# Separate software pipeline for the last image's second pass, reusing PSUM banks and staging buffers that the first pass no longer needs

A Trainium2 kernel in raw Bass, reviewed for correctness before it was run.

## The reference

~~~python
import numpy as np
import jax
import jax.numpy as jnp
def _softmax(x, axis=-1):
    return jax.nn.softmax(x, axis=axis)
def _gelu(x):
    return jax.nn.gelu(x, approximate=True)
def _silu(x):
    return jax.nn.silu(x)
def _sigmoid(x):
    return jax.nn.sigmoid(x)
def _layernorm(x, axis=-1, eps=1e-5):
    m = jnp.mean(x, axis=axis, keepdims=True)
    v = jnp.var(x, axis=axis, keepdims=True)
    return (x - m) / jnp.sqrt(v + eps)
def _scatter_add(tgt, idx, src, axis=0):
    return tgt.at[idx].add(src)
def _segment_sum(src, seg, n):
    return jax.ops.segment_sum(src, seg, n)
kernel_name = 'mk_conv_seq_d1_conv_nchw256_db4037'
def setup_inputs(seed: int = 0):
    np.random.seed(seed)
    _w = jnp.asarray
    def _rec_inputs():
        import jax
        import jax.numpy as jnp
        _gk = jax.random.key(seed)
        x = -7.109e-05 + 0.9999 * jax.random.normal(jax.random.fold_in(_gk, 1), (16, 256, 128, 128), jnp.float32)
        return x
    x = _rec_inputs()
    def _L0_conv_setup():
        import jax, jax.numpy as jnp
        import numpy as np
        EPS = 1e-12
        NUM_CLASSES = 80
        def _l2_normalize(x, axis):
            n = jnp.sqrt(jnp.sum(x * x, axis=axis, keepdims=True))
            return x / jnp.maximum(n, EPS)
        key = jax.random.key(seed)
        k1, k2, k3, k4 = jax.random.split(key, 4)
        B, C, H, W = (16, 256, 128, 128)
        N = NUM_CLASSES
        features = jax.random.normal(k1, (B, C, H, W), dtype=jnp.float32)
        centroids = jax.random.normal(k2, (N, C), dtype=jnp.float32)
        fc_w = jax.random.normal(k3, (C, C, 1, 1), dtype=jnp.float32) * 0.02
        fc_b = jax.random.normal(k4, (C,), dtype=jnp.float32) * 0.01
        return {'features': features, 'centroids': centroids, 'fc_w': fc_w, 'fc_b': fc_b}
    _L0_conv_all = _L0_conv_setup()
    _L0_conv_in = {k: v for k, v in _L0_conv_all.items() if k in ('centroids', 'fc_w', 'fc_b', )}
    del _L0_conv_all
    return {
        "x": x,
        "L0_conv_centroids": _L0_conv_in["centroids"],
        "L0_conv_fc_w": _L0_conv_in["fc_w"],
        "L0_conv_fc_b": _L0_conv_in["fc_b"],
    }
def reference(x, L0_conv_centroids, L0_conv_fc_w, L0_conv_fc_b):
    import jax
    import jax.numpy as jnp
    def _L0_conv_ref(features, centroids, fc_w, fc_b):
        import jax, jax.numpy as jnp
        import numpy as np
        EPS = 1e-12
        NUM_CLASSES = 80
        def _l2_normalize(x, axis):
            n = jnp.sqrt(jnp.sum(x * x, axis=axis, keepdims=True))
            return x / jnp.maximum(n, EPS)
        N = centroids.shape[0]
        sim = jnp.einsum('bchw,nc->bnhw', _l2_normalize(features, axis=1), _l2_normalize(centroids, axis=1))
        idx = jnp.argmax(sim, axis=1)
        mask = jax.nn.one_hot(idx, N, axis=1, dtype=features.dtype)
        sum_x = jnp.einsum('bnhw,bchw->bnc', mask, features)
        count = jnp.sum(mask, axis=(2, 3))[:, :, None]
        cent = sum_x / jnp.maximum(count, 1.0)
        delta = jnp.einsum('bnhw,bnc->bchw', mask, cent) - features
        alpha = jnp.exp(-jnp.mean(jnp.square(delta), axis=1, keepdims=True))
        x = features + alpha * delta
        out = jnp.einsum('bchw,oc->bohw', x, fc_w[:, :, 0, 0]) + fc_b[None, :, None, None]
        return jax.nn.relu(out)
    def _gn(v, G=32, eps=1e-5):
        B_, C_, H_, W_ = v.shape
        g = v.reshape(B_, G, C_ // G, H_, W_)
        m = jnp.mean(g, axis=(2, 3, 4), keepdims=True)
        s = jnp.var(g, axis=(2, 3, 4), keepdims=True)
        return ((g - m) / jnp.sqrt(s + eps)).reshape(v.shape)
    def _ln_c(v, eps=1e-6):
        m = jnp.mean(v, axis=1, keepdims=True)
        s = jnp.var(v, axis=1, keepdims=True)
        return (v - m) / jnp.sqrt(s + eps)
    def _ln_t(v, eps=1e-5):
        m = jnp.mean(v, axis=-1, keepdims=True)
        s = jnp.var(v, axis=-1, keepdims=True)
        return (v - m) / jnp.sqrt(s + eps)
    def _to_tokens(v):
        B_, C_, H_, W_ = v.shape
        return v.reshape(B_, C_, H_ * W_).transpose(0, 2, 1)
    def _from_tokens(t, like):
        B_, C_, H_, W_ = like.shape
        return t.transpose(0, 2, 1).reshape(B_, C_, H_, W_)
    x = _L0_conv_ref(x, L0_conv_centroids, L0_conv_fc_w, L0_conv_fc_b)
    return x
_drawn_inputs = setup_inputs
def setup_inputs(seed=0):
    import zlib
    import numpy as np
    out = dict(_drawn_inputs(seed))
    spreads = {}
    factors = {}
    for name, (base, spread) in spreads.items():
        noise = np.random.default_rng([zlib.crc32(name.encode()), seed]).standard_normal(out[name].shape)
        drawn = base * np.exp(spread * noise) if base else spread * noise
        out[name] = jnp.asarray(drawn.astype(out[name].dtype))
    for name, factor in factors.items():
        out[name] = (out[name] * factor).astype(out[name].dtype)
    return out
~~~

## The kernel before

This version passed the check below.

~~~python
from contextlib import ExitStack
import concourse.bass as bass
from concourse import mybir
FP32 = mybir.dt.float32
FP32R = mybir.dt.float32r
BF16 = mybir.dt.bfloat16
I32 = mybir.dt.int32
ALU = mybir.AluOpType
ACT = mybir.ActivationFunctionType
AX_X = mybir.AxisListType.X
EPS = 1e-12
def centre_smoothing_conv_kernel(nc, x, centroids, fc_w, fc_b, out):
    B, C, H, W = x.shape
    N = centroids.shape[0]
    O = fc_w.shape[0]
    P = 128
    KC = C // P
    OC = O // P
    PIX = 512
    T = PIX // P
    BLOCKS = H * W // PIX
    U = 4
    GROUPS = BLOCKS // U
    CX = C + 2
    x_v = x.rearrange("b (k p) h w -> b p k (h w)", p=P)
    out_v = out.rearrange("b (k p) h w -> b p k (h w)", p=P)
    ctx = ExitStack()
    with ctx:
        def sb(name, shape, dt=FP32):
            return ctx.enter_context(nc.sbuf_tensor(name, shape, dt))
        def pb(name, shape, dt=FP32):
            return ctx.enter_context(nc.psum_tensor(name, shape, dt))
        def sem(name):
            return ctx.enter_context(nc.semaphore(name))
        image = sb("image", [P, BLOCKS, KC, PIX])
        stage = sb("stage", [P, U, KC, PIX])
        ranks = sb("ranks", [P, BLOCKS, T])
        x_hi = sb("x_hi", [P, 2, T, CX], FP32R)
        x_lo = sb("x_lo", [P, 2, T, C], FP32R)
        mask = sb("mask", [P, 2, T, N], FP32R)
        mask16 = sb("mask16", [P, T, N], BF16)
        tied = sb("tied", [P, T, N], BF16)
        rank = tied
        order = sb("order", [P, T, N], BF16)
        best = sb("best", [P, T])
        best_rank = sb("best_rank", [P, T])
        mask_t = sb("mask_t", [N, PIX], FP32R)
        delta = sb("delta", [P, KC, PIX])
        square = sb("square", [P, KC, PIX])
        sq_sum = square[:, 0]
        alpha = square[:, 1]
        moved = sb("moved", [P, KC, PIX])
        moved_hi = sb("moved_hi", [P, KC, PIX], FP32R)
        moved_lo = sb("moved_lo", [P, KC, PIX], FP32R)
        result = sb("result", [P, 2, OC, PIX])
        centre = square[0:N, 0, 0:C]
        centre_hi = sb("centre_hi", [N, C], FP32R)
        centre_lo = sb("centre_lo", [N, C], FP32R)
        count = sb("count", [N, 2])
        class_t = sb("class_t", [P, KC, N])
        w_hi = sb("w_hi", [P, KC, O], FP32R)
        w_lo = sb("w_lo", [P, KC, O], FP32R)
        bias = sb("bias", [P, OC])
        zeros = sb("zeros", [P, CX], BF16)
        ones = sb("ones", [P, P])
        ident = sb("ident", [P, P])
        ident16 = sb("ident16", [P, P], BF16)
        norm = sb("norm", [N, 6])
        cent_in = moved[0:N, 1, 0:C]
        cent_sq = square[0:N, 0, 0:C]
        w_in = delta[:, :, 0:C]
        order_i = moved[:, 0, 0:T * N].bitcast(I32)
        sim_ps = pb("sim_ps", [P, T, N])
        xt_ps = [pb(f"xt_ps{n}", [P, T // 2, C]) for n in range(2)]
        sum_ps = pb("sum_ps", [N, CX])
        centre_ps = [pb(f"centre_ps{n}", [P, PIX]) for n in range(KC)]
        dist_ps = centre_ps[0]
        conv_ps = [pb(f"conv_ps{n}", [P, PIX]) for n in range(OC)]
        mt_ps = conv_ps[1][:, 0:PIX // 2].bitcast(BF16)
        s_const = sem("s_const")
        s_in = sem("s_in")
        s_setup_act = sem("s_setup_act")
        s_setup_dve = sem("s_setup_dve")
        s_setup_pe = sem("s_setup_pe")
        s_load = [sem(f"s_load{n}") for n in range(U)]
        s_copy = [sem(f"s_copy{n}") for n in range(U)]
        s_store = [sem(f"s_store{n}") for n in range(2)]
        s_sim = sem("s_sim")
        s_xt = sem("s_xt")
        s_best = sem("s_best")
        s_kept = sem("s_kept")
        s_mask = sem("s_mask")
        s_mask16 = sem("s_mask16")
        s_hi = sem("s_hi")
        s_lo = sem("s_lo")
        s_sum = sem("s_sum")
        s_cchain = sem("s_cchain")
        s_centre = sem("s_centre")
        s_mt = sem("s_mt")
        s_mtc = sem("s_mtc")
        s_cpix = sem("s_cpix")
        s_delta = sem("s_delta")
        s_square = sem("s_square")
        s_sqsum = sem("s_sqsum")
        s_dist = sem("s_dist")
        s_alpha = sem("s_alpha")
        s_scaled = sem("s_scaled")
        s_scaled1 = sem("s_scaled1")
        s_moved = sem("s_moved")
        s_moved_hi = sem("s_moved_hi")
        s_moved_lo = sem("s_moved_lo")
        s_conv = sem("s_conv")
        s_result = sem("s_result")
        block = ctx.enter_context(nc.Block())
        def rounds(eng, group, finish):
            def rest_of_round(b1, b2):
                with eng.Fori(1, GROUPS) as j:
                    group(b1, b2, j, False, False)
                finish(b1, b2)
            group(0, None, 0, True, False)
            rest_of_round(0, None)
            group(1, 0, 0, True, False)
            rest_of_round(1, 0)
            with eng.Fori(2, B) as b:
                group(b, b - 1, 0, True, True)
                rest_of_round(b, b - 1)
            group(None, B - 1, 0, True, True)
            rest_of_round(None, B - 1)
        def start(eng, *counters):
            for counter in counters:
                eng.sem_inc(counter, 1)
        def done(n):
            return n + 1
        def landed(n):
            return (n + 1) * 16
        def nth(b, j, u):
            return b * BLOCKS + j * U + u
        def place(j, u):
            return bass.ds(j * U + u, 1)
        @block.sync
        def _(sp):
            for counter in (*s_load, *s_copy, *s_store):
                sp.sem_inc(counter, 16)
            sp.dma_start(cent_in, centroids).then_inc(s_in, 16)
            sp.dma_start(w_in, fc_w.rearrange("(k p) c h w -> p k (c h w)", p=P)).then_inc(s_in, 16)
            sp.dma_start(bias[:, :], fc_b.rearrange("(k p) -> p k", p=P),
                         allow_slow_non_contiguous=True).then_inc(s_in, 16)
            with sp.Fori(0, B) as b:
                with sp.Fori(0, GROUPS) as j:
                    for u in range(U):
                        sp.wait_ge(s_copy[u], landed(b * GROUPS + j))
                        sp.dma_start(stage[:, u], x_v[b, :, :, bass.ds((j * U + u) * PIX, PIX)]
                                     ).then_inc(s_load[u], 16)
        @block.gpsimd
        def _(pool):
            start(pool, s_scaled1, s_moved_lo)
            nc.gpsimd.memset(ident[:, :], 0.0).then_inc(s_const, 1)
            pool.wait_ge(s_const, 1)
            nc.gpsimd.affine_select(out=ident[:, :], in_=ident[:, :], compare_op=ALU.not_equal, fill=1.0, base=0,
                                    pattern=[[-1, P]], channel_multiplier=1).then_inc(s_const, 1)
            nc.gpsimd.iota(order_i, pattern=[[0, T], [-1, N]], base=N,
                           channel_multiplier=0).then_inc(s_const, 1)
            pool.wait_ge(s_const, 3)
            nc.gpsimd.tensor_copy(ident16[:, :], ident[:, :]).then_inc(s_const, 1)
            nc.gpsimd.tensor_copy(order[:, :, :].rearrange("p t n -> p (t n)"), order_i).then_inc(s_const, 1)
            nc.gpsimd.memset(ones[:, :], 1.0).then_inc(s_const, 1)
            nc.gpsimd.memset(zeros[:, :], 0.0).then_inc(s_const, 1)
            nc.gpsimd.memset(x_hi[:, :, :, C:CX].bitcast(FP32), 1.0).then_inc(s_const, 1)
            def move(n):
                pool.wait_ge(s_alpha, done(n + 1))
                nc.gpsimd.tensor_tensor(delta[:, 1], delta[:, 1], alpha, ALU.mult).then_inc(s_scaled1, 1)
                for k in range(KC):
                    pool.wait_ge(s_moved_hi, done(n * KC + k + 1))
                    nc.gpsimd.tensor_tensor(moved_lo[:, k], moved[:, k], moved_hi[:, k].bitcast(FP32),
                                            ALU.subtract).then_inc(s_moved_lo, 1)
            def group(b1, b2, j, first, carried):
                for u in range(U):
                    if b2 is not None and not (first and u == 0):
                        move(nth(b2, j, u) - 1)
            def finish(b1, b2):
                if b2 is not None:
                    move(nth(b2, GROUPS, -1))
            rounds(pool, group, finish)
        @block.scalar
        def _(act):
            start(act, s_hi, s_mtc, s_square, s_alpha, s_moved_hi, s_result)
            act.wait_ge(s_in, 48)
            nc.scalar.activation(cent_sq, cent_in, ACT.Square, accum_out=norm[:, 0:1]).then_inc(s_setup_act, 1)
            act.wait_ge(s_setup_act, 1)
            nc.scalar.activation(norm[:, 1:2], norm[:, 0:1], ACT.Sqrt).then_inc(s_setup_act, 1)
            nc.scalar.activation(norm[:, 4:5], norm[:, 0:1], ACT.Exp, scale=-1.0)
            for k in range(KC):
                act.wait_ge(s_setup_pe, k + 1)
                nc.scalar.activation(w_hi[:, k, :], conv_ps[k][:, 0:O], ACT.Copy).then_inc(s_setup_act, 1)
            def weigh(n):
                act.wait_ge(s_dist, done(n + 1))
                nc.scalar.activation(alpha, dist_ps[:, :], ACT.Exp, scale=-1.0 / C).then_inc(s_alpha, 1)
            def upper(n):
                for k in range(KC):
                    act.wait_ge(s_moved, done(n * KC + k + 1))
                    nc.scalar.activation(moved_hi[:, k], moved[:, k], ACT.Copy).then_inc(s_moved_hi, 1)
            def upper_x(g, u, n):
                act.wait_ge(s_xt, done(2 * g + n + 1))
                nc.scalar.activation(x_hi[:, u % 2, 2 * n:2 * n + 2, 0:C], xt_ps[n][:, :, :], ACT.Copy).then_inc(s_hi, 1)
            def convolved(b2, j, u):
                n = nth(b2, j, u)
                slot = u % 2
                act.wait_ge(s_store[slot], landed(b2 * (BLOCKS // 2) + j * (U // 2) + u // 2))
                for m, o in enumerate(reversed(range(OC))):
                    act.wait_ge(s_conv, done(n * OC + m + 1))
                    nc.scalar.activation(result[:, slot, o], conv_ps[o][:, :], ACT.Relu,
                                         bias=bias[:, o:o + 1]).then_inc(s_result, 1)
                act.wait_ge(s_result, done((n + 1) * OC))
                act.dma_start(out_v[b2, :, :, bass.ds((j * U + u) * PIX, PIX)], result[:, slot]
                              ).then_inc(s_store[slot], 16)
            def keep(j, u):
                act.dma_start(image[:, place(j, u)].rearrange("p a k n -> p (a k n)"),
                              stage[:, u % U].rearrange("p k n -> p (k n)")).then_inc(s_copy[u % U], 16)
            def group(b1, b2, j, first, carried):
                for u in range(U):
                    behind = not (first and u == 0)
                    if b1 is not None:
                        g = nth(b1, j, u)
                    if b2 is None:
                        upper_x(g, u, 0)
                        upper_x(g, u, 1)
                        keep(j, u)
                        continue
                    h = nth(b2, j, u)
                    if behind:
                        weigh(h - 1)
                    act.wait_ge(s_mt, done(h + 1))
                    nc.scalar.activation(mask_t[:, :], mt_ps[0:N, :], ACT.Copy).then_inc(s_mtc, 1)
                    if behind:
                        upper(h - 1)
                    if b1 is not None:
                        upper_x(g, u, 0)
                        upper_x(g, u, 1)
                        if behind:
                            keep(j, u - 1)
                    for k in range(KC):
                        act.wait_ge(s_delta, done(h * KC + k + 1))
                        nc.scalar.activation(square[:, k], delta[:, k], ACT.Square).then_inc(s_square, 1)
                    if behind:
                        convolved(b2, j, u - 1)
                    elif carried:
                        convolved(b2 - 1, GROUPS, -1)
            def finish(b1, b2):
                if b2 is not None:
                    weigh(nth(b2, GROUPS, -1))
                    upper(nth(b2, GROUPS, -1))
                    if b1 is not None:
                        keep(GROUPS, -1)
            rounds(act, group, finish)
            convolved(B - 1, GROUPS, -1)
            for slot in range(2):
                act.wait_ge(s_store[slot], landed(B * BLOCKS // 2))
        @block.vector
        def _(dve):
            start(dve, s_sqsum, s_best, s_kept, s_mask, s_mask16, s_lo, s_cchain, s_centre, s_delta, s_scaled, s_moved)
            squared, root, r, s = (norm[:, n:n + 1] for n in range(4))
            steps = [0]
            def then(ins):
                steps[0] += 1
                ins.then_inc(s_setup_dve, 1)
                dve.wait_ge(s_setup_dve, steps[0])
            dve.wait_ge(s_setup_act, 2)
            then(nc.vector.tensor_scalar(root, root, EPS, None, ALU.max))
            then(nc.vector.reciprocal(r, root))
            then(nc.vector.tensor_tensor(s, squared, r, ALU.mult))
            then(nc.vector.tensor_tensor(s, s, root, ALU.add))
            then(nc.vector.tensor_scalar(s, s, 0.5, EPS, ALU.mult, ALU.max))
            then(nc.vector.reciprocal(r, s))
            then(nc.vector.tensor_scalar(cent_sq, cent_in, r, None, ALU.mult))
            dve.wait_ge(s_setup_pe, KC + 1)
            then(nc.vector.tensor_copy(class_t[:, :, :], sim_ps[:, 0:KC, :]))
            for k in range(KC):
                dve.wait_ge(s_setup_act, 3 + k)
                then(nc.vector.tensor_tensor(w_lo[:, k, :], conv_ps[k][:, 0:O], w_hi[:, k, :].bitcast(FP32),
                                             ALU.subtract))
            dve.wait_ge(s_const, 8)
            def per_class(v):
                return v.unsqueeze(2).to_broadcast([P, T, N])
            def move(n, j, u):
                dve.wait_ge(s_alpha, done(n + 1))
                nc.vector.tensor_tensor(delta[:, 0], delta[:, 0], alpha, ALU.mult).then_inc(s_scaled, 1)
                for k, scaled in enumerate((s_scaled, s_scaled1)):
                    dve.wait_ge(scaled, done(n + 1))
                    nc.vector.tensor_tensor(moved[:, k], image[:, place(j, u), k].rearrange("p a n -> p (a n)"),
                                            delta[:, k], ALU.add).then_inc(s_moved, 1)
            def rest_x(g, u, n):
                dve.wait_ge(s_hi, done(2 * g + n + 1))
                nc.vector.tensor_tensor(x_lo[:, u % 2, 2 * n:2 * n + 2, :], xt_ps[n][:, :, :],
                                        x_hi[:, u % 2, 2 * n:2 * n + 2, 0:C].bitcast(FP32),
                                        ALU.subtract).then_inc(s_lo, 1)
            def class_mask(n, at):
                dve.wait_ge(s_kept, done(n + 1))
                nc.vector.tensor_tensor(mask16[:, :, :], order[:, :, :],
                                        per_class(ranks[:, at].rearrange("p a t -> p (a t)")),
                                        ALU.is_equal).then_inc(s_mask16, 1)
            def group(b1, b2, j, first, carried):
                for u in range(U):
                    if b2 is not None:
                        h = nth(b2, j, u)
                        if not (first and u == 0):
                            class_mask(h, place(j, u))
                        if not (first and u == 0):
                            move(h - 1, j, u - 1)
                    if b1 is not None:
                        g = nth(b1, j, u)
                        dve.wait_ge(s_sim, done(g + 1))
                        nc.vector.reduce_max(best[:, :], sim_ps[:, :, :], AX_X).then_inc(s_best, 1)
                    if b2 is not None:
                        dve.wait_ge(s_copy[u], landed(b2 * GROUPS + j + 1))
                        dve.wait_ge(s_moved, done(h * KC))
                        for k in range(KC):
                            dve.wait_ge(s_cpix, done(h * KC + k + 1))
                            nc.vector.tensor_tensor(delta[:, k], centre_ps[k][:, :],
                                                    image[:, place(j, u), k].rearrange("p a n -> p (a n)"),
                                                    ALU.subtract).then_inc(s_delta, 1)
                    if b1 is not None:
                        dve.wait_ge(s_best, done(4 * g + 1))
                        nc.vector.tensor_tensor(tied[:, :, :], sim_ps[:, :, :], per_class(best[:, :]),
                                                ALU.is_equal).then_inc(s_best, 1)
                        rest_x(g, u, 0)
                    if b2 is not None:
                        dve.wait_ge(s_square, done((h + 1) * KC))
                        nc.vector.tensor_tensor(sq_sum, square[:, 0], square[:, 1], ALU.add).then_inc(s_sqsum, 1)
                    if b1 is not None:
                        dve.wait_ge(s_best, done(4 * g + 2))
                        nc.vector.tensor_tensor(rank[:, :, :], tied[:, :, :], order[:, :, :],
                                                ALU.mult).then_inc(s_best, 1)
                        rest_x(g, u, 1)
                        dve.wait_ge(s_best, done(4 * g + 3))
                        dve.wait_ge(s_kept, done(g))
                        nc.vector.reduce_max(best_rank[:, :], rank[:, :, :], AX_X).then_inc(s_best, 1)
                        dve.wait_ge(s_best, done(4 * g + 4))
                        nc.vector.tensor_tensor(mask[:, u % 2], order[:, :, :], per_class(best_rank[:, :]),
                                                ALU.is_equal).then_inc(s_mask, 1)
                        if b2 is not None:
                            dve.wait_ge(s_mask16, done(h + 1))
                        nc.vector.tensor_scalar(ranks[:, place(j, u)].rearrange("p a t -> p (a t)"),
                                                best_rank[:, :], 1.0, None, ALU.mult).then_inc(s_kept, 1)
            def finish(b1, b2):
                if b1 is not None:
                    class_mask(nth(b1, 0, 0), place(0, 0))
                if b2 is not None:
                    move(nth(b2, GROUPS, -1), GROUPS, -1)
                if b1 is None:
                    return
                dve.wait_ge(s_sum, done((b1 + 1) * BLOCKS))
                nc.vector.tensor_scalar(count[:, 0:1], sum_ps[:, C:C + 1], 1.0, None, ALU.max).then_inc(s_cchain, 1)
                dve.wait_ge(s_cchain, done(b1 * 4 + 1))
                nc.vector.reciprocal(count[:, 1:2], count[:, 0:1]).then_inc(s_cchain, 1)
                dve.wait_ge(s_cchain, done(b1 * 4 + 2))
                nc.vector.tensor_scalar(centre, sum_ps[:, 0:C], count[:, 1:2], None,
                                        ALU.mult).then_inc(s_cchain, 1)
                dve.wait_ge(s_cchain, done(b1 * 4 + 3))
                nc.vector.tensor_copy(centre_hi[:, :], centre).then_inc(s_cchain, 1)
                dve.wait_ge(s_cchain, done(b1 * 4 + 4))
                nc.vector.tensor_tensor(centre_lo[:, :], centre, centre_hi[:, :].bitcast(FP32),
                                        ALU.subtract).then_inc(s_centre, 1)
            rounds(dve, group, finish)
        @block.tensor
        def _(pe):
            start(pe, s_sim, s_xt, s_sum, s_mt, s_cpix, s_dist, s_conv)
            pe.wait_ge(s_in, 48)
            pe.wait_ge(s_const, 8)
            for k in range(KC):
                for o in range(OC):
                    last = nc.tensor.transpose(conv_ps[k][:, o * P:(o + 1) * P], w_in[:, o, k * P:(k + 1) * P],
                                               ident[:, :])
                last.then_inc(s_setup_pe, 1)
            pe.wait_ge(s_setup_dve, 7)
            for k in range(KC):
                last = nc.tensor.transpose(sim_ps[:, k, :], cent_sq[:, k * P:(k + 1) * P], ident[0:N, 0:N])
            last.then_inc(s_setup_pe, 1)
            pe.wait_ge(s_setup_act, 4)
            pe.wait_ge(s_setup_dve, 10)
            def convolve(n):
                pe.wait_ge(s_result, done(n * OC))
                for k in range(KC):
                    pe.wait_ge(s_moved_hi, done(n * KC + k + 1))
                    for o in reversed(range(OC)):
                        for w in (w_hi, w_lo):
                            nc.tensor.matmul(conv_ps[o][:, :], w[:, k, o * P:(o + 1) * P], moved_hi[:, k],
                                             start=(k == 0 and w is w_hi), stop=False)
                for k in range(KC):
                    pe.wait_ge(s_moved_lo, done(n * KC + k + 1))
                    for o in reversed(range(OC)):
                        last = nc.tensor.matmul(conv_ps[o][:, :], w_hi[:, k, o * P:(o + 1) * P], moved_lo[:, k],
                                                start=False, stop=(k == KC - 1))
                        if k == KC - 1:
                            last.then_inc(s_conv, 1)
            def distance(n):
                pe.wait_ge(s_sqsum, done(n + 1))
                nc.tensor.matmul(dist_ps[:, :], ones[:, :], sq_sum, start=True, stop=True).then_inc(s_dist, 1)
            def pick_centres(h, b2, wait_centre):
                if wait_centre:
                    pe.wait_ge(s_centre, done(b2 + 1))
                pe.wait_ge(s_mtc, done(h + 1))
                pe.wait_ge(s_alpha, done(h))
                for k in range(KC):
                    nc.tensor.matmul(centre_ps[k][:, :], centre_hi[:, k * P:(k + 1) * P], mask_t[:, :],
                                     start=True, stop=False)
                    nc.tensor.matmul(centre_ps[k][:, :], centre_lo[:, k * P:(k + 1) * P], mask_t[:, :],
                                     start=False, stop=True).then_inc(s_cpix, 1)
            def clear_sums(b1):
                pe.wait_ge(s_centre, done(b1))
                nc.tensor.matmul(sum_ps[:, :], zeros[:, 0:N], zeros[:, :], start=True, stop=False,
                                 skip_group_check=True)
            def add_to_sums(n, u):
                pe.wait_ge(s_mask, done(n + 1))
                pe.wait_ge(s_lo, done(2 * (n + 1)))
                for t in range(T):
                    nc.tensor.matmul(sum_ps[:, :], mask[:, u % 2, t, :], x_hi[:, u % 2, t, :], start=False,
                                     stop=False, skip_group_check=True)
                    last = nc.tensor.matmul(sum_ps[:, 0:C], mask[:, u % 2, t, :], x_lo[:, u % 2, t, :],
                                            start=False, stop=False, skip_group_check=True)
                last.then_inc(s_sum, 1)
            def group(b1, b2, j, first, carried):
                for u in range(U):
                    behind = not (first and u == 0)
                    convolve_behind = behind or carried
                    def products(tiles):
                        for t in tiles:
                            for k in range(KC):
                                last = nc.tensor.matmul(sim_ps[:, t, :], stage[:, u, k, t * P:(t + 1) * P],
                                                        class_t[:, k, :], start=(k == 0), stop=(k == KC - 1))
                        return last
                    if b1 is not None:
                        g = nth(b1, j, u)
                        pe.wait_ge(s_load[u], landed(b1 * GROUPS + j + 1))
                        if behind:
                            pe.wait_ge(s_best, done(4 * g - 2))
                        else:
                            pe.wait_ge(s_mask, done(g))
                        products(range(T // 2))
                    if b2 is not None and behind:
                        distance(nth(b2, j, u) - 1)
                    if b1 is not None:
                        products(range(T // 2, T)).then_inc(s_sim, 1)
                    if b2 is not None:
                        h = nth(b2, j, u)
                        pe.wait_ge(s_result, done((h - 1 if convolve_behind else h) * OC))
                        pe.wait_ge(s_mask16, done(h + 1))
                        for t in range(T):
                            last = nc.tensor.transpose(mt_ps[0:N, t * P:(t + 1) * P], mask16[:, t, :],
                                                       ident16[:, :])
                        last.then_inc(s_mt, 1)
                    if b1 is not None:
                        pe.wait_ge(s_lo, done(2 * g))
                        for t in range(T):
                            for k in range(KC):
                                last = nc.tensor.transpose(xt_ps[t // 2][:, t % 2, k * P:(k + 1) * P],
                                                           stage[:, u, k, t * P:(t + 1) * P], ident[:, :])
                            if t % 2:
                                last.then_inc(s_xt, 1)
                    if b2 is not None:
                        pick_centres(h, b2, not behind)
                    if b1 is not None and behind:
                        if first and u == 1:
                            clear_sums(b1)
                        add_to_sums(g - 1, u - 1)
                    if b2 is not None and convolve_behind:
                        convolve(h - 1)
            def finish(b1, b2):
                if b2 is not None:
                    distance(nth(b2, GROUPS, -1))
                if b1 is not None:
                    add_to_sums(nth(b1, GROUPS, -1), -1)
            rounds(pe, group, finish)
            convolve(B * BLOCKS - 1)
_INS = ["x", "L0_conv_centroids", "L0_conv_fc_w", "L0_conv_fc_b"]
def kernel(**inputs):
    import numpy as _np
    import concourse.bacc as _bacc
    from concourse import mybir as _mybir
    from concourse.bass_utils import run_bass_kernel_spmd as _run
    nc = _bacc.Bacc("TRN2", target_bir_lowering=False, num_devices=1)
    arrays, args = {}, []
    for name in _INS:
        a = _np.ascontiguousarray(inputs[name])
        arrays[f"in_{name}_dram"] = a
        args.append(nc.dram_tensor(f"in_{name}_dram", a.shape, _mybir.dt.from_np(a.dtype), kind="ExternalInput").ap())
    shape = inputs["x"].shape
    out_shape = (shape[0], inputs["L0_conv_fc_w"].shape[0], shape[2], shape[3])
    args.append(nc.dram_tensor("out_0_dram", out_shape, _mybir.dt.float32, kind="ExternalOutput").ap())
    centre_smoothing_conv_kernel(nc, *args)
    r = _run(nc, [arrays], core_ids=[0])
    return r.results[0]["out_0_dram"]
~~~

## The change

The last image has no following image to overlap with, so the general round leaves engines waiting on one another. The change takes that round out of `rounds` and gives every engine its own `step` schedule, in which centre picking, distance, blend and convolution of neighbouring blocks overlap. `stage` becomes two delta and two square buffers, `xt_ps` a second centre pair, the sum bank the distance output and the similarity bank the transposed mask. The shared bodies become helpers that take the buffer as a default argument, and the earlier rounds should behave as before.

~~~diff
--- before.py
+++ after.py
@@ -71,13 +71,19 @@
         w_in = delta[:, :, 0:C]
         order_i = moved[:, 0, 0:T * N].bitcast(I32)
         sim_ps = pb("sim_ps", [P, T, N])
         xt_ps = [pb(f"xt_ps{n}", [P, T // 2, C]) for n in range(2)]
-        sum_ps = pb("sum_ps", [N, CX])
+        sum_bank = pb("sum_bank", [P, PIX])
+        sum_ps = sum_bank[0:N, 0:CX]
         centre_ps = [pb(f"centre_ps{n}", [P, PIX]) for n in range(KC)]
         dist_ps = centre_ps[0]
         conv_ps = [pb(f"conv_ps{n}", [P, PIX]) for n in range(OC)]
         mt_ps = conv_ps[1][:, 0:PIX // 2].bitcast(BF16)
+        delta_last = [stage[:, n] for n in range(2)]
+        square_last = [stage[:, 2 + n] for n in range(2)]
+        centre_last = [centre_ps, xt_ps]
+        dist_last = sum_bank
+        mt_last = sim_ps[:, :, :].rearrange("p t n -> p (t n)")[:, 0:PIX // 2].bitcast(BF16)
         s_const = sem("s_const")
         s_in = sem("s_in")
         s_setup_act = sem("s_setup_act")
         s_setup_dve = sem("s_setup_dve")
@@ -123,10 +129,20 @@
             rest_of_round(1, 0)
             with eng.Fori(2, B) as b:
                 group(b, b - 1, 0, True, True)
                 rest_of_round(b, b - 1)
-            group(None, B - 1, 0, True, True)
-            rest_of_round(None, B - 1)
+        def last_round(eng, step):
+            def group(j, steps):
+                for u in range(steps):
+                    step(j, u)
+            group(0, U)
+            with eng.Fori(1, GROUPS - 1) as j:
+                group(j, U)
+            group(GROUPS - 1, U)
+            group(GROUPS, 2)
+        def there(j, u):
+            return not isinstance(j, int) or 0 <= j * U + u < BLOCKS
+        LAST = (B - 1) * BLOCKS
         def start(eng, *counters):
             for counter in counters:
                 eng.sem_inc(counter, 1)
         def done(n):
@@ -134,8 +150,10 @@
         def landed(n):
             return (n + 1) * 16
         def nth(b, j, u):
             return b * BLOCKS + j * U + u
+        def bank(ps):
+            return ps[:, :] if len(ps.shape) == 2 else ps[:, :, :].rearrange("p t n -> p (t n)")
         def place(j, u):
             return bass.ds(j * U + u, 1)
         @block.sync
         def _(sp):
@@ -165,9 +183,9 @@
             nc.gpsimd.tensor_copy(order[:, :, :].rearrange("p t n -> p (t n)"), order_i).then_inc(s_const, 1)
             nc.gpsimd.memset(ones[:, :], 1.0).then_inc(s_const, 1)
             nc.gpsimd.memset(zeros[:, :], 0.0).then_inc(s_const, 1)
             nc.gpsimd.memset(x_hi[:, :, :, C:CX].bitcast(FP32), 1.0).then_inc(s_const, 1)
-            def move(n):
+            def move(n, delta=delta, alpha=alpha):
                 pool.wait_ge(s_alpha, done(n + 1))
                 nc.gpsimd.tensor_tensor(delta[:, 1], delta[:, 1], alpha, ALU.mult).then_inc(s_scaled1, 1)
                 for k in range(KC):
                     pool.wait_ge(s_moved_hi, done(n * KC + k + 1))
@@ -180,8 +198,12 @@
             def finish(b1, b2):
                 if b2 is not None:
                     move(nth(b2, GROUPS, -1))
             rounds(pool, group, finish)
+            def step(j, u):
+                if there(j, u - 1):
+                    move(LAST + j * U + u - 1, delta_last[(u - 1) % 2], square_last[(u - 1) % 2][:, 1])
+            last_round(pool, step)
         @block.scalar
         def _(act):
             start(act, s_hi, s_mtc, s_square, s_alpha, s_moved_hi, s_result)
             act.wait_ge(s_in, 48)
@@ -191,9 +213,9 @@
             nc.scalar.activation(norm[:, 4:5], norm[:, 0:1], ACT.Exp, scale=-1.0)
             for k in range(KC):
                 act.wait_ge(s_setup_pe, k + 1)
                 nc.scalar.activation(w_hi[:, k, :], conv_ps[k][:, 0:O], ACT.Copy).then_inc(s_setup_act, 1)
-            def weigh(n):
+            def weigh(n, alpha=alpha, dist_ps=dist_ps):
                 act.wait_ge(s_dist, done(n + 1))
                 nc.scalar.activation(alpha, dist_ps[:, :], ACT.Exp, scale=-1.0 / C).then_inc(s_alpha, 1)
             def upper(n):
                 for k in range(KC):
@@ -212,48 +234,66 @@
                                          bias=bias[:, o:o + 1]).then_inc(s_result, 1)
                 act.wait_ge(s_result, done((n + 1) * OC))
                 act.dma_start(out_v[b2, :, :, bass.ds((j * U + u) * PIX, PIX)], result[:, slot]
                               ).then_inc(s_store[slot], 16)
+            def squares(n, delta=delta, square=square):
+                for k in range(KC):
+                    act.wait_ge(s_delta, done(n * KC + k + 1))
+                    nc.scalar.activation(square[:, k], delta[:, k], ACT.Square).then_inc(s_square, 1)
+            def transposed_mask(n, mt_ps=mt_ps):
+                act.wait_ge(s_mt, done(n + 1))
+                nc.scalar.activation(mask_t[:, :], mt_ps[0:N, :], ACT.Copy).then_inc(s_mtc, 1)
             def keep(j, u):
                 act.dma_start(image[:, place(j, u)].rearrange("p a k n -> p (a k n)"),
                               stage[:, u % U].rearrange("p k n -> p (k n)")).then_inc(s_copy[u % U], 16)
             def group(b1, b2, j, first, carried):
                 for u in range(U):
                     behind = not (first and u == 0)
-                    if b1 is not None:
-                        g = nth(b1, j, u)
+                    g = nth(b1, j, u)
                     if b2 is None:
                         upper_x(g, u, 0)
                         upper_x(g, u, 1)
                         keep(j, u)
                         continue
                     h = nth(b2, j, u)
                     if behind:
                         weigh(h - 1)
-                    act.wait_ge(s_mt, done(h + 1))
-                    nc.scalar.activation(mask_t[:, :], mt_ps[0:N, :], ACT.Copy).then_inc(s_mtc, 1)
+                    transposed_mask(h)
                     if behind:
                         upper(h - 1)
-                    if b1 is not None:
-                        upper_x(g, u, 0)
-                        upper_x(g, u, 1)
-                        if behind:
-                            keep(j, u - 1)
-                    for k in range(KC):
-                        act.wait_ge(s_delta, done(h * KC + k + 1))
-                        nc.scalar.activation(square[:, k], delta[:, k], ACT.Square).then_inc(s_square, 1)
+                    upper_x(g, u, 0)
+                    upper_x(g, u, 1)
+                    if behind:
+                        keep(j, u - 1)
+                    squares(h)
                     if behind:
                         convolved(b2, j, u - 1)
                     elif carried:
                         convolved(b2 - 1, GROUPS, -1)
             def finish(b1, b2):
                 if b2 is not None:
                     weigh(nth(b2, GROUPS, -1))
                     upper(nth(b2, GROUPS, -1))
-                    if b1 is not None:
-                        keep(GROUPS, -1)
+                    keep(GROUPS, -1)
             rounds(act, group, finish)
-            convolved(B - 1, GROUPS, -1)
+            def step(j, u):
+                h = LAST + j * U + u
+                if there(j, u + 1):
+                    act.wait_ge(s_cpix, done((h + 1) * KC))
+                    transposed_mask(h + 1, mt_last)
+                if there(j, u):
+                    squares(h, delta_last[u % 2], square_last[u % 2])
+                if there(j, u - 2):
+                    convolved(B - 1, j, u - 2)
+                if there(j, u):
+                    weigh(h, square_last[u % 2][:, 1], dist_last)
+                if there(j, u - 1):
+                    upper(h - 1)
+            transposed_mask(LAST, mt_last)
+            convolved(B - 2, GROUPS, -1)
+            for u in range(2, 4):
+                act.wait_ge(s_copy[u], landed(B * GROUPS))
+            last_round(act, step)
             for slot in range(2):
                 act.wait_ge(s_store[slot], landed(B * BLOCKS // 2))
         @block.vector
         def _(dve):
@@ -280,11 +320,12 @@
                                              ALU.subtract))
             dve.wait_ge(s_const, 8)
             def per_class(v):
                 return v.unsqueeze(2).to_broadcast([P, T, N])
-            def move(n, j, u):
+            def scale(n, delta=delta, alpha=alpha):
                 dve.wait_ge(s_alpha, done(n + 1))
                 nc.vector.tensor_tensor(delta[:, 0], delta[:, 0], alpha, ALU.mult).then_inc(s_scaled, 1)
+            def move(n, j, u, delta=delta):
                 for k, scaled in enumerate((s_scaled, s_scaled1)):
                     dve.wait_ge(scaled, done(n + 1))
                     nc.vector.tensor_tensor(moved[:, k], image[:, place(j, u), k].rearrange("p a n -> p (a n)"),
                                             delta[:, k], ALU.add).then_inc(s_moved, 1)
@@ -292,8 +333,17 @@
                 dve.wait_ge(s_hi, done(2 * g + n + 1))
                 nc.vector.tensor_tensor(x_lo[:, u % 2, 2 * n:2 * n + 2, :], xt_ps[n][:, :, :],
                                         x_hi[:, u % 2, 2 * n:2 * n + 2, 0:C].bitcast(FP32),
                                         ALU.subtract).then_inc(s_lo, 1)
+            def differences(n, j, u, delta=delta, centre_ps=centre_ps):
+                for k in range(KC):
+                    dve.wait_ge(s_cpix, done(n * KC + k + 1))
+                    nc.vector.tensor_tensor(delta[:, k], bank(centre_ps[k]),
+                                            image[:, place(j, u), k].rearrange("p a n -> p (a n)"),
+                                            ALU.subtract).then_inc(s_delta, 1)
+            def sum_squares(n, square=square):
+                dve.wait_ge(s_square, done((n + 1) * KC))
+                nc.vector.tensor_tensor(square[:, 0], square[:, 0], square[:, 1], ALU.add).then_inc(s_sqsum, 1)
             def class_mask(n, at):
                 dve.wait_ge(s_kept, done(n + 1))
                 nc.vector.tensor_tensor(mask16[:, :, :], order[:, :, :],
                                         per_class(ranks[:, at].rearrange("p a t -> p (a t)")),
@@ -303,52 +353,42 @@
                     if b2 is not None:
                         h = nth(b2, j, u)
                         if not (first and u == 0):
                             class_mask(h, place(j, u))
-                        if not (first and u == 0):
+                            scale(h - 1)
                             move(h - 1, j, u - 1)
-                    if b1 is not None:
-                        g = nth(b1, j, u)
-                        dve.wait_ge(s_sim, done(g + 1))
-                        nc.vector.reduce_max(best[:, :], sim_ps[:, :, :], AX_X).then_inc(s_best, 1)
+                    g = nth(b1, j, u)
+                    dve.wait_ge(s_sim, done(g + 1))
+                    nc.vector.reduce_max(best[:, :], sim_ps[:, :, :], AX_X).then_inc(s_best, 1)
                     if b2 is not None:
                         dve.wait_ge(s_copy[u], landed(b2 * GROUPS + j + 1))
                         dve.wait_ge(s_moved, done(h * KC))
-                        for k in range(KC):
-                            dve.wait_ge(s_cpix, done(h * KC + k + 1))
-                            nc.vector.tensor_tensor(delta[:, k], centre_ps[k][:, :],
-                                                    image[:, place(j, u), k].rearrange("p a n -> p (a n)"),
-                                                    ALU.subtract).then_inc(s_delta, 1)
-                    if b1 is not None:
-                        dve.wait_ge(s_best, done(4 * g + 1))
-                        nc.vector.tensor_tensor(tied[:, :, :], sim_ps[:, :, :], per_class(best[:, :]),
-                                                ALU.is_equal).then_inc(s_best, 1)
-                        rest_x(g, u, 0)
+                        differences(h, j, u)
+                    dve.wait_ge(s_best, done(4 * g + 1))
+                    nc.vector.tensor_tensor(tied[:, :, :], sim_ps[:, :, :], per_class(best[:, :]),
+                                            ALU.is_equal).then_inc(s_best, 1)
+                    rest_x(g, u, 0)
                     if b2 is not None:
-                        dve.wait_ge(s_square, done((h + 1) * KC))
-                        nc.vector.tensor_tensor(sq_sum, square[:, 0], square[:, 1], ALU.add).then_inc(s_sqsum, 1)
-                    if b1 is not None:
-                        dve.wait_ge(s_best, done(4 * g + 2))
-                        nc.vector.tensor_tensor(rank[:, :, :], tied[:, :, :], order[:, :, :],
-                                                ALU.mult).then_inc(s_best, 1)
-                        rest_x(g, u, 1)
-                        dve.wait_ge(s_best, done(4 * g + 3))
-                        dve.wait_ge(s_kept, done(g))
-                        nc.vector.reduce_max(best_rank[:, :], rank[:, :, :], AX_X).then_inc(s_best, 1)
-                        dve.wait_ge(s_best, done(4 * g + 4))
-                        nc.vector.tensor_tensor(mask[:, u % 2], order[:, :, :], per_class(best_rank[:, :]),
-                                                ALU.is_equal).then_inc(s_mask, 1)
-                        if b2 is not None:
-                            dve.wait_ge(s_mask16, done(h + 1))
-                        nc.vector.tensor_scalar(ranks[:, place(j, u)].rearrange("p a t -> p (a t)"),
-                                                best_rank[:, :], 1.0, None, ALU.mult).then_inc(s_kept, 1)
+                        sum_squares(h)
+                    dve.wait_ge(s_best, done(4 * g + 2))
+                    nc.vector.tensor_tensor(rank[:, :, :], tied[:, :, :], order[:, :, :],
+                                            ALU.mult).then_inc(s_best, 1)
+                    rest_x(g, u, 1)
+                    dve.wait_ge(s_best, done(4 * g + 3))
+                    dve.wait_ge(s_kept, done(g))
+                    nc.vector.reduce_max(best_rank[:, :], rank[:, :, :], AX_X).then_inc(s_best, 1)
+                    dve.wait_ge(s_best, done(4 * g + 4))
+                    nc.vector.tensor_tensor(mask[:, u % 2], order[:, :, :], per_class(best_rank[:, :]),
+                                            ALU.is_equal).then_inc(s_mask, 1)
+                    if b2 is not None:
+                        dve.wait_ge(s_mask16, done(h + 1))
+                    nc.vector.tensor_scalar(ranks[:, place(j, u)].rearrange("p a t -> p (a t)"),
+                                            best_rank[:, :], 1.0, None, ALU.mult).then_inc(s_kept, 1)
             def finish(b1, b2):
-                if b1 is not None:
-                    class_mask(nth(b1, 0, 0), place(0, 0))
+                class_mask(nth(b1, 0, 0), place(0, 0))
                 if b2 is not None:
+                    scale(nth(b2, GROUPS, -1))
                     move(nth(b2, GROUPS, -1), GROUPS, -1)
-                if b1 is None:
-                    return
                 dve.wait_ge(s_sum, done((b1 + 1) * BLOCKS))
                 nc.vector.tensor_scalar(count[:, 0:1], sum_ps[:, C:C + 1], 1.0, None, ALU.max).then_inc(s_cchain, 1)
                 dve.wait_ge(s_cchain, done(b1 * 4 + 1))
                 nc.vector.reciprocal(count[:, 1:2], count[:, 0:1]).then_inc(s_cchain, 1)
@@ -360,8 +400,28 @@
                 dve.wait_ge(s_cchain, done(b1 * 4 + 4))
                 nc.vector.tensor_tensor(centre_lo[:, :], centre, centre_hi[:, :].bitcast(FP32),
                                         ALU.subtract).then_inc(s_centre, 1)
             rounds(dve, group, finish)
+            def step(j, u):
+                h = LAST + j * U + u
+                if there(j, u):
+                    dve.wait_ge(s_moved, done((h - 1) * KC))
+                    differences(h, j, u, delta_last[u % 2], centre_last[u % 2])
+                if there(j, u - 1):
+                    scale(h - 1, delta_last[(u - 1) % 2], square_last[(u - 1) % 2][:, 1])
+                if there(j, u):
+                    sum_squares(h, square_last[u % 2])
+                if there(j, u - 1):
+                    dve.wait_ge(s_moved_lo, done((h - 1) * KC))
+                    move(h - 1, j, u - 1, delta_last[(u - 1) % 2])
+                if there(j, u + 2):
+                    dve.wait_ge(s_mt, done(h + 2))
+                    class_mask(h + 2, place(j, u + 2))
+            dve.wait_ge(s_mt, done(LAST + 1))
+            class_mask(LAST + 1, place(0, 1))
+            for u in range(U):
+                dve.wait_ge(s_copy[u], landed(B * GROUPS))
+            last_round(dve, step)
         @block.tensor
         def _(pe):
             start(pe, s_sim, s_xt, s_sum, s_mt, s_cpix, s_dist, s_conv)
             pe.wait_ge(s_in, 48)
@@ -391,30 +451,32 @@
                         last = nc.tensor.matmul(conv_ps[o][:, :], w_hi[:, k, o * P:(o + 1) * P], moved_lo[:, k],
                                                 start=False, stop=(k == KC - 1))
                         if k == KC - 1:
                             last.then_inc(s_conv, 1)
-            def distance(n):
+            def distance(n, dist_ps=dist_ps, sq_sum=sq_sum):
                 pe.wait_ge(s_sqsum, done(n + 1))
                 nc.tensor.matmul(dist_ps[:, :], ones[:, :], sq_sum, start=True, stop=True).then_inc(s_dist, 1)
-            def pick_centres(h, b2, wait_centre):
-                if wait_centre:
-                    pe.wait_ge(s_centre, done(b2 + 1))
-                pe.wait_ge(s_mtc, done(h + 1))
-                pe.wait_ge(s_alpha, done(h))
-                for k in range(KC):
-                    nc.tensor.matmul(centre_ps[k][:, :], centre_hi[:, k * P:(k + 1) * P], mask_t[:, :],
+            def transpose_mask(n, mt_ps=mt_ps):
+                pe.wait_ge(s_mask16, done(n + 1))
+                for t in range(T):
+                    last = nc.tensor.transpose(mt_ps[0:N, t * P:(t + 1) * P], mask16[:, t, :], ident16[:, :])
+                last.then_inc(s_mt, 1)
+            def pick_centres(n, centre_ps=centre_ps):
+                pe.wait_ge(s_mtc, done(n + 1))
+                for k in range(KC):
+                    nc.tensor.matmul(bank(centre_ps[k]), centre_hi[:, k * P:(k + 1) * P], mask_t[:, :],
                                      start=True, stop=False)
-                    nc.tensor.matmul(centre_ps[k][:, :], centre_lo[:, k * P:(k + 1) * P], mask_t[:, :],
+                    nc.tensor.matmul(bank(centre_ps[k]), centre_lo[:, k * P:(k + 1) * P], mask_t[:, :],
                                      start=False, stop=True).then_inc(s_cpix, 1)
             def clear_sums(b1):
                 pe.wait_ge(s_centre, done(b1))
-                nc.tensor.matmul(sum_ps[:, :], zeros[:, 0:N], zeros[:, :], start=True, stop=False,
+                nc.tensor.matmul(sum_ps, zeros[:, 0:N], zeros[:, :], start=True, stop=False,
                                  skip_group_check=True)
             def add_to_sums(n, u):
                 pe.wait_ge(s_mask, done(n + 1))
                 pe.wait_ge(s_lo, done(2 * (n + 1)))
                 for t in range(T):
-                    nc.tensor.matmul(sum_ps[:, :], mask[:, u % 2, t, :], x_hi[:, u % 2, t, :], start=False,
+                    nc.tensor.matmul(sum_ps, mask[:, u % 2, t, :], x_hi[:, u % 2, t, :], start=False,
                                      stop=False, skip_group_check=True)
                     last = nc.tensor.matmul(sum_ps[:, 0:C], mask[:, u % 2, t, :], x_lo[:, u % 2, t, :],
                                             start=False, stop=False, skip_group_check=True)
                 last.then_inc(s_sum, 1)
@@ -427,38 +489,34 @@
                             for k in range(KC):
                                 last = nc.tensor.matmul(sim_ps[:, t, :], stage[:, u, k, t * P:(t + 1) * P],
                                                         class_t[:, k, :], start=(k == 0), stop=(k == KC - 1))
                         return last
-                    if b1 is not None:
-                        g = nth(b1, j, u)
-                        pe.wait_ge(s_load[u], landed(b1 * GROUPS + j + 1))
-                        if behind:
-                            pe.wait_ge(s_best, done(4 * g - 2))
-                        else:
-                            pe.wait_ge(s_mask, done(g))
-                        products(range(T // 2))
+                    g = nth(b1, j, u)
+                    pe.wait_ge(s_load[u], landed(b1 * GROUPS + j + 1))
+                    if behind:
+                        pe.wait_ge(s_best, done(4 * g - 2))
+                    else:
+                        pe.wait_ge(s_mask, done(g))
+                    products(range(T // 2))
                     if b2 is not None and behind:
                         distance(nth(b2, j, u) - 1)
-                    if b1 is not None:
-                        products(range(T // 2, T)).then_inc(s_sim, 1)
+                    products(range(T // 2, T)).then_inc(s_sim, 1)
                     if b2 is not None:
                         h = nth(b2, j, u)
                         pe.wait_ge(s_result, done((h - 1 if convolve_behind else h) * OC))
-                        pe.wait_ge(s_mask16, done(h + 1))
-                        for t in range(T):
-                            last = nc.tensor.transpose(mt_ps[0:N, t * P:(t + 1) * P], mask16[:, t, :],
-                                                       ident16[:, :])
-                        last.then_inc(s_mt, 1)
-                    if b1 is not None:
-                        pe.wait_ge(s_lo, done(2 * g))
-                        for t in range(T):
-                            for k in range(KC):
-                                last = nc.tensor.transpose(xt_ps[t // 2][:, t % 2, k * P:(k + 1) * P],
-                                                           stage[:, u, k, t * P:(t + 1) * P], ident[:, :])
-                            if t % 2:
-                                last.then_inc(s_xt, 1)
+                        transpose_mask(h)
+                    pe.wait_ge(s_lo, done(2 * g))
+                    for t in range(T):
+                        for k in range(KC):
+                            last = nc.tensor.transpose(xt_ps[t // 2][:, t % 2, k * P:(k + 1) * P],
+                                                       stage[:, u, k, t * P:(t + 1) * P], ident[:, :])
+                        if t % 2:
+                            last.then_inc(s_xt, 1)
                     if b2 is not None:
-                        pick_centres(h, b2, not behind)
+                        if not behind:
+                            pe.wait_ge(s_centre, done(b2 + 1))
+                        pe.wait_ge(s_alpha, done(h))
+                        pick_centres(h)
                     if b1 is not None and behind:
                         if first and u == 1:
                             clear_sums(b1)
                         add_to_sums(g - 1, u - 1)
@@ -466,12 +524,27 @@
                         convolve(h - 1)
             def finish(b1, b2):
                 if b2 is not None:
                     distance(nth(b2, GROUPS, -1))
-                if b1 is not None:
-                    add_to_sums(nth(b1, GROUPS, -1), -1)
+                add_to_sums(nth(b1, GROUPS, -1), -1)
             rounds(pe, group, finish)
-            convolve(B * BLOCKS - 1)
+            def step(j, u):
+                h = LAST + j * U + u
+                if there(j, u - 2):
+                    convolve(h - 2)
+                if there(j, u + 1):
+                    pick_centres(h + 1, centre_last[(u + 1) % 2])
+                if there(j, u):
+                    pe.wait_ge(s_alpha, done(h))
+                    distance(h, dist_last, square_last[u % 2][:, 0])
+                if there(j, u + 2):
+                    transpose_mask(h + 2, mt_last)
+            transpose_mask(LAST, mt_last)
+            convolve(LAST - 1)
+            pe.wait_ge(s_centre, done(B))
+            pick_centres(LAST, centre_last[0])
+            transpose_mask(LAST + 1, mt_last)
+            last_round(pe, step)
 _INS = ["x", "L0_conv_centroids", "L0_conv_fc_w", "L0_conv_fc_b"]
 def kernel(**inputs):
     import numpy as _np
     import concourse.bacc as _bacc
~~~

## The check

The check is the build for the chip, then a run in the instruction-level simulator with its race detector on. The run must end, and the outputs must be finite and agree with the reference within bounds. The ways it can end:

A. it passes
B. a data race: two accesses to the same memory (SBUF, PSUM or DRAM) that nothing orders, a PSUM bank conflict among them
C. a semaphore race: a wait that different increments can meet, or an increment or clear that is not ordered with a wait and can change what the wait sees
D. deadlock or hang: instructions wait on each other for ever, whether the build finds the cycle, the simulator stops, or the run times out
E. NaN or inf turns up in an output or on the way
F. wrong values: finite, but they differ from the reference by more than the check allows
G. a read of memory that was never written or still holds another tile's data, or an access out of bounds
H. the build refuses the kernel: no space, an operand or instruction that the hardware rules do not allow, or a check of the builder such as low-precision accumulation
I. the chip stops the program with an error

## The review, before the run

Notation: h = 480 + i, i = 0..33, with 32 blocks of the last image. `last_round` runs i = 0–3, then j = 1..6, then 28–31, then 32–33. With j in a loop, `j*U+u+2` is at most 29 and `u-2` gives at least 2, so `there` returning True is right. The last `convolve(511)` and `convolved` run at i = 33, and the last `move` and `upper` at i = 32.

**`stage` reused while copies are in flight.** Each `s_copy[u]` ends at 16 + 128·16, which is `landed(B * GROUPS)`. DVE waits for all four and ACT for 2 and 3 before writing. Each `keep` is issued after ACT's `s_xt` wait, so PE's reads of `stage` are finished too.

**Delta buffers, depth two.** `differences(h)` waits `s_moved` ≥ `done((h - 1) * KC)`, so `move(h-2)` is complete. That move waited on `s_scaled` and `s_scaled1`. ACT's read in `squares(h-2)` precedes `sum_squares(h-2)`.

**Square buffers, which also hold alpha.** `squares(h)` waits on `s_delta(h)`, which carries the completion of `move(h-2)` and so both scalings by that alpha. PE's read of the sum is closed by `weigh(h-2)` waiting on `s_dist`.

**`moved`.** Distance(h-1) no longer follows convolve(h-2), so the old implicit ordering is gone. The new `dve.wait_ge(s_moved_lo, done((h - 1) * KC))` replaces it: both subtractions of h-2 are finished, and each followed its `upper`.

**`moved_hi` and `moved_lo`.** ACT runs `convolved(h-2)`, which waits on `s_conv`, before `upper(h-1)`. Pool's subtraction follows `s_moved_hi(h-1)`.

**PSUM banks.**
- Similarity bank: DVE waited for its last `tied` read before `class_mask(480)`, whose `s_mask16` gates the first transpose. Later rewrites follow PE's `s_mtc` wait in `pick_centres(h+1)`. 256 of 320 fp32 columns are used.
- Sum bank: `s_centre` ≥ `done(16)` closes DVE's reads (16 increments plus the start). Later, `s_alpha` ≥ `done(h)` closes `weigh(h-1)`.
- `xt_ps`: `add_to_sums(511)` waited on `s_lo` = `done(1024)`, and those subtractions followed `s_hi`.
- Centre banks: distance(h-1) waited on `s_sqsum`, so `differences(h-1)` has finished before `pick_centres(h+1)` overwrites the same parity. For h = 480 the old distance in `centre_ps[0]` was read by `weigh(479)`, ordered by `convolve(479)` waiting on `s_moved_hi`.
- Capacity: eight one-bank tensors fill the eight banks of the Trainium skill's "PSUM — Partial Sum Buffer" page.

**Masks.** `class_mask(h+2)` waits `s_mt` ≥ `done(h+2)`, so PE has read the previous `mask16`. ACT waits `s_cpix` ≥ `done((h + 1) * KC)` before rewriting `mask_t`.

**Deadlock.** In step i PE runs convolve(h-2), pick(h+1), distance(h), mask(h+2). Convolve needs only step i-1 work from ACT and Pool. Pick needs ACT's first action, which needs pick(h) and mask(h+1) from step i-1. Distance needs `sum_squares(h)`, which DVE reaches after `weigh(h-1)`. No backward edge remains. In the prologue, transpose(480) and `convolve(479)` precede the `s_centre` wait, and DVE signals `s_centre` before waiting on `s_mt`.

**Stores.** `convolved(B - 2, GROUPS, -1)` is block 479 in slot 1, waiting `landed(239)`. Indices stay consecutive, and each slot ends at 256.

**Earlier rounds.** The helpers keep order and waits. Moving `s_alpha` before `s_mtc` on PE is harmless. Dropping the `b1 is not None` tests is sound, since `rounds` now always passes b1.

**Shapes and numerics.** `bank()` flattens `xt_ps` to 512 columns. Operand dtypes and arithmetic are unchanged, and the bf16 transposes write whole aligned words.

**Least trusted place:** `distance` into `sum_bank`. The sums never issue `stop=True`; they carry `skip_group_check=True`, but the distance matmul does not. If skipped matmuls still leave a group open, a checker could object. The flag most plausibly removes them from that tracking, and DVE already read the unclosed sums in the passing version. `start=True` itself overwrites correctly.

A 87%, B 4%, C 1%, D 2%, E 0.5%, F 2%, G 1%, H 2%, I 0.5%

Forecast: A

## The result

The version passed the check.

## Which parts matter

Each of these was run through the same check:

- the change without its part at lines 216 to 255 (from `def keep(j, u):`) of the kernel before: deadlocked ("DeadlockException: Deadlock detected! / simulate(): machine quiescent with 41 timeline(s) still parked — deadlock: /   core 0 I-1447: parked on SemWait { wait: SyncWait { sync_type: semaphore, id: 114, ant_name: Some("s_store1"), wait_mode: sem_ge_imm, wait_value: Some(4096), wait_reg: None }, receive_overhead_ns: 4 }")

## Why

The pass rests on semaphore orderings that replace what the old round gave for free. One run with a part left out bears on the counts; the rest follows from the code.

**The scalar schedule and its store counts (decided by a run).** `rounds` no longer runs the last image's second pass, so after it ACT has retired blocks 0 to 478. The full change then issues `convolved(B - 2, GROUPS, -1)` for block 479 and the remaining blocks through `last_round(act, step)`.

In the run without that part, ACT goes from `rounds` straight to `convolved(B - 1, GROUPS, -1)`. There slot is 1 and the wait is `landed(15 * 16 + 16 - 1)`, which is 256 · 16 = 4096, the value in the tool's message. By then `s_store1` has its starting 16 and 239 odd-block stores (1 to 477), so 3840. The missing 256 are the 16 stores of the odd blocks 479 to 509. ACT alone issues stores, and in that program none of those 16 exists before the wait or after it, so ACT waits on work it never issues. In the full version the stores precede the wait, block by block.

**`moved`.** In the old loop `distance(h-1)` came after `convolve(h-2)` on PE, so alpha of h-1 implied that Pool had finished with `moved` of h-2. In the new step `convolve(h - 2)` comes a step after `distance(h-1)`. The line `dve.wait_ge(s_moved_lo, done((h - 1) * KC))` restores the order: both subtractions of h-2 are complete, and each waited on `s_moved_hi`. Without it, DVE could overwrite `moved` while Pool reads it (not run).

**`stage` as delta and square buffers.** Each `s_copy[u]` ends at 16 + 128 · 16, equal to `landed(B * GROUPS)`. DVE waits for all four before writing `delta_last`, ACT for 2 and 3 before writing `square_last`. Reuse two blocks later is held by `dve.wait_ge(s_moved, done((h - 1) * KC))`, which closes `move(h-2)` and so both scalings by the alpha kept in `square[:, 1]`. With a bound one block looser, the waits inside `move(h-2)` would still put both scalings first, but that move's own reads of delta and the new delta write would be ordered by DVE program order alone (not run).

**PSUM banks.**
- Transposed mask in the similarity bank: PE's `s_mtc` wait in `pick_centres(h + 1, ...)` precedes `transpose_mask(h + 2, mt_last)`, so ACT has copied the earlier mask out.
- Distance in the sum bank: `pe.wait_ge(s_centre, done(B))` closes DVE's reads of the sums, and `pe.wait_ge(s_alpha, done(h))` closes ACT's read of the previous distance.
- Centre pairs: `distance` of h-1 waited on `s_sqsum`, which follows `differences` of h-1, before `pick_centres(h + 1, ...)` writes that parity again.

**`mask16` and `mask_t`.** `dve.wait_ge(s_mt, done(h + 2))` lets PE finish reading before `class_mask(h + 2, ...)`. `act.wait_ge(s_cpix, done((h + 1) * KC))` lets the centre matmuls of h finish before ACT rewrites `mask_t`. Setting that bound one block later would ask for `pick_centres(h + 1)`, which itself waits for that copy: a cycle (not run).

**What is not settled.** No run removes a single wait, so the need for each is argued from code. The message names one of 41 parked timelines; the others are not shown. Whether the new schedule is faster is not shown.

## On a chip

No chip run is shown. By the Trainium skill's PSUM page, two engines in one bank and quadrant at once raise an error on the chip and can return wrong data, so the reused banks depend there on the semaphore order, which rests on the code and this simulator pass. Any gain in time is open, and nothing shown bears on it.

## The review in hindsight

The forecast was right. The deciding step was listing each reused buffer with its last reader and asking which line now orders the two, above all for `moved`: the review saw that "Distance(h-1) no longer follows convolve(h-2)" and found the `s_moved_lo` wait that replaces it.

Its store count, "block 479 in slot 1, waiting `landed(239)`", with consecutive indices, is the area that the run with a part left out exercises. The 4096 in that message fits the same arithmetic carried on to block 511.

The least trusted place, the distance matmul into `sum_bank` after sums that never set `stop=True`, raised no objection in the check. The review held that open on a plausible reading of `skip_group_check=True`; the pass settles it for this kernel only.

## What to carry to other kernels

When a round is taken out of a shared loop and given its own schedule, change every engine that ran it, and recount each semaphore at the seam: a wait whose target includes increments from the removed trips parks for ever if no new code makes those increments, as in the run without the scalar part. When the order of work on one engine changes, look for orderings that the old order gave without a wait of their own, and find the line that now supplies each. For a PSUM bank given a new role, name the last reader of the old role and the semaphore that closes it, because the chip does not arbitrate.
